# A change to a kernel

A Trainium2 kernel in raw Bass. Each change is traced through the code before it is run; then its result is given, and at the end why.

## The inputs

The reference program's inputs, by name, type and shape:

~~~text
L0_attn_x: float32 [4, 2048, 256]
L0_attn_w_qkv: float32 [768, 256]
L0_attn_w_out: float32 [256, 256]
L0_ffn_w_router: float32 [8, 256]
L0_ffn_w_gate: float32 [512, 256]
L0_ffn_w_down: float32 [8, 256, 512]
L0_c: float32 [4, 256]
L0_wmod: float32 [256, 1536]
~~~

## The kernel

This version passes the check below. Parts that the changes do not touch are left out, as marked.

~~~python
from contextlib import ExitStack
import concourse.bass as bass
from concourse import mybir
F32 = mybir.dt.float32
BF16 = mybir.dt.bfloat16
F32R = mybir.dt.float32r
I32 = mybir.dt.int32
ALU = mybir.AluOpType
ACT = mybir.ActivationFunctionType
AX_X = mybir.AxisListType.X
P = 128
D = 256
DC = D // P
H = 16
DH = D // H
HC = H // DC
VW = 32
SW = DH + 1
SPLIT = ((0, 0), (0, 1), (1, 0))
BATCH = 4
SEQ = 2048
TOK = BATCH * SEQ
TILES = TOK // P
GT = 4
GROUPS = TILES // GT
GW = GT * P
E = 8
F = 512
FC = F // P
CAP = 1280
SLOTS = E * CAP
ROW = D + 4 + D
BW = 256
BS = CAP // BW
BIG = 1.0e5
LN_EPS = 1e-5
DEN_EPS = 1e-6
NR = 29
def adaln_block(nc, x, wqkv, wo, wr, wg, wd, c, wmod, out, xe, mod_rows):
    with ExitStack() as ctx:
        def sb(name, shape, dt=F32):
            return ctx.enter_context(nc.sbuf_tensor(name, shape, dt))
        def ps(name):
            return ctx.enter_context(nc.psum_tensor(name, [P, 512], F32))
        def sem(name):
            return ctx.enter_context(nc.semaphore(name))
        X = sb("X", [P, TILES, D])
        QT = sb("QT", [P, 2, DC, GW])
        QM = sb("QM", [P, 2, 2, DC, P])
        KT = sb("KT", [P, 2, DC, GW])
        VA = sb("VA", [P, 2, GT, H, SW])
# ... lines 52 to 55 left out
        EX = sb("EX", [P, 2, GW])
        Kn = sb("Kn", [P, 2, D])
        Sbd = sb("Sbd", [P, H, VW])
        OTs = sb("OTs", [P, GT, P])
        An = sb("An", [P, H, DH])
        ATs = sb("ATs", [P, 2, DC, P], F32R)
        og = sb("og", [P, D])
        w_qkv = sb("w_qkv", [P, 2, DC, 3 * D], F32R)
        w_o = sb("w_o", [P, 2, DC, D], F32R)
        w_r = sb("w_r", [P, DC, 32])
        lgT = sb("lgT", [P, P])
        w_g = sb("w_g", [P, 2, DC, F], F32R)
# ... lines 68 to 70 left out
        MB = sb("MB", [P, BATCH, 3, D])
        ident = sb("ident", [P, P])
        tri = sb("tri", [P, 2, P])
        before = sb("before", [P, P], BF16)
# ... lines 75 to 122 left out
        with ExitStack() as attention:
            Sm = attention.enter_context(nc.sbuf_tensor("Sm", [P, 2, H, P], F32))
        QS = sb("QS", [P, 2, FC, BW], F32R)
        KS = sb("KS", [P, 2, DC, BW], F32R)
        w_d_lo = sb("w_d_lo", [P, FC, D], F32R)
        Smf = Sm[:].rearrange("p a h i -> p (a h i)")
        mod12 = Smf[0:BATCH, DC * 6 * D:(DC * 6 + 4) * D].rearrange("p (k d) -> p k d", k=4)
        tmp, sgn = (EX[0:BATCH, i, :].rearrange("p (k d) -> p k d", k=2) for i in range(2))
# ... lines 131 to 133 left out
        EXf = EX[:].rearrange("p a n -> p (a n)")
        Hf = Hrow[:].rearrange("p a t r -> p (a t r)")
        w_qkv_raw = Hf[:, 0:DC * 3 * D].rearrange("p (c n) -> p c n", c=DC)
        w_o_raw = Hf[:, DC * 3 * D:DC * 4 * D].rearrange("p (c n) -> p c n", c=DC)
        w_g_raw = h2T[:]
        hT_raw = N1[:].rearrange("p t d -> p (t d)").rearrange("p (c n) -> p c n", c=DC)
        VAf = VA[:].rearrange("p a t h w -> p (a t h w)")
# ... lines 141 to 146 left out
        WD = [[wq_flat[:, k * 1024:(k + 1) * 1024].rearrange("p (f n) -> p f n", f=FC) for k in range(2)],
              [wq_flat[:, 2048:3072].rearrange("p (f n) -> p f n", f=FC), w_d_lo[:]]]
        Xr = [Hrow[:, i // 2, (i % 2) * 2:(i % 2) * 2 + 2, :] for i in range(4)]
        Xr.append(QTf[:, 0:2 * ROW].rearrange("p (a r) -> p a r", a=2))
        XT = [a.rearrange("p (k c n) -> p k c n", k=2, c=DC)
              for a in (KS[:].rearrange("p k c n -> p (k c n)"), w_o[:].rearrange("p k c n -> p (k c n)"))]
        Ys = [EXf[:, i * 512:(i + 1) * 512].rearrange("p (a n) -> p a n", a=2) for i in range(2)]
        bs = [VAf[:, 2048 + i * 16:2064 + i * 16] for i in range(2)]
        desti = [sb(f"desti{i}", [P, 2], I32) for i in range(2)]
        PJ = [ps("PJ0"), ps("PJ1")]
        SCW = ctx.enter_context(nc.psum_tensor("SCW", [P, 2, 512], F32))
        SC = [SCW[:, k, :] for k in range(2)]
        OB = ps("OB")
        SB = ps("SB")
        MA = ps("MA")
        MD = ps("MD")
        lg_ps = PJ[1][:, P:2 * P].rearrange("p (t w) -> p t w", t=GT)
        pos_ps = MD[:, 0:GT * E].rearrange("p (t e) -> p t e", t=GT)
        x_in = [sem("x_in0"), sem("x_in1")]
        w_in = sem("w_in")
        c_in = sem("c_in")
# ... lines 168 to 185 left out
        pj_full = sem("pj_full")
        pj_read = sem("pj_read")
        phi_done = sem("phi_done")
        w_hi = sem("w_hi")
        w_lo = sem("w_lo")
        h_raw = sem("h_raw")
        h_hi = sem("h_hi")
        h_lo = sem("h_lo")
        q_masked = sem("q_masked")
        sc_full = sem("sc_full")
        sm_done = sem("sm_done")
        knt_full = sem("knt_full")
        kn_done = sem("kn_done")
# ... lines 199 to 204 left out
        rden_done = sem("rden_done")
        an_done = sem("an_done")
        at_full = sem("at_full")
        at_hi = sem("at_hi")
        at_lo = sem("at_lo")
        op_full = sem("op_full")
        og_done = sem("og_done")
        x1_done = sem("x1_done")
# ... lines 213 to 227 left out
        taken = sem("taken")
# ... lines 229 to 249 left out
        N_CONST = 16
        block = ctx.enter_context(nc.Block())
        def at_least(eng, s, n):
            if not (isinstance(n, int) and n <= 0):
                eng.wait_ge(s, n)
        def run_slots(eng, slot, early=None, early_at=1):
            for it in (-1, 0, 1):
                for j in range(8):
                    slot(it, j, it * 8 + j)
                    if early and it == -1 and j == early_at:
                        early()
            with eng.Fori(2, TILES // 8 - 1) as it:
                for j in range(8):
                    slot(it, j, 24 + j)
            for it in (TILES // 8 - 1, TILES // 8):
                for j in range(8):
                    slot(it, j, it * 8 + j)
            for j in range(2):
                slot(TILES // 8 + 1, j, TILES + 8 + j)
        def tile_ok(n):
            return 0 <= n < TILES
        def group_ok(n):
            return 0 <= n < GROUPS
        def halves(it, back):
            return (it - back) // 2 if isinstance(it, int) else (it - back) // 2
        def headslot(r):
            return [2 * r, 2 * r + 1]
        @block.sync
        def _(sp):
# ... lines 279 to 292 left out
            def leave(i, k):
                g = i * 2 + k
                sp.wait_ge(x1_done, g * GT + GT)
                sp.dma_start(out[bass.ds(g * GW, GW), :].rearrange("(t p) d -> p t d", p=P),
                             X[:, bass.ds(g * GT, GT), :]).then_inc(stored, 16)
                at_least(sp, sent[k], i * 128)
                sp.dma_start(Hrow[:, k, :, D + 4:ROW],
                             mod_rows[bass.ds(i // 2, 1), 3 * D:4 * D].unsqueeze(1).to_broadcast([P, GT, D])
                             ).then_inc(gb_in[k], 16)
            sp.wait_ge(w_lo, 2)
            for k in range(2):
                leave(0, k)
            with sp.Fori(1, GROUPS // 2) as i:
                for k in range(2):
                    leave(i, k)
            def load_wd(ep, k, n):
                if n >= 1:
                    sp.wait_ge(wd_hi, ep * 2 + k - 1)
                    sp.wait_ge(wd_lo, ep * 2 + k - 1)
                sp.dma_start(WD_raw[k].rearrange("p f n -> p (f n)"),
                             wd[bass.ds((ep * 2 + k) * P, P), :]).then_inc(wd_in[k], 16)
# ... lines 314 to 320 left out
            def load_rows(ep, s, n):
                S = ep * (2 * BS) + s
                if n >= BS:
                    sp.wait_ge(ys_done, 2 * (S - BS) + 2)
                sp.dma_start(Xr[s % BS],
                             xe[bass.ds(S * BW, BW), :].rearrange("(a p) r -> p a r", p=P)
                             ).then_inc(rows_in[s % BS], 16)
            def expert_pair(ep, n):
                for s in range(2 * BS):
                    if s % BS == 0 and not (n == 0 and s == 0):
                        load_wd(ep, s // BS, n)
                    load_rows(ep, s, 10 * n + s)
# ... lines 333 to 336 left out
        def _(pool):
# ... lines 338 to 377 left out
            def breather(k):
                pool.tensor_tensor(idle[:, k:k + 1], mhalf[:, 0:1], mhalf[:, 0:1], ALU.add).then_inc(breath, 1)
            def slot_(it, j, n):
                T = it * 8 + j
                G = it * 2 + j // 4
# ... lines 383 to 410 left out
                def send(half):
                    for t in (2 * half, 2 * half + 1):
                        for k in range(2):
                            pool.indirect_dma_start(
                                xe, bass.IndirectOffsetOnAxis(sloti[:, k, t:t + 1], 0), Hrow[:, 1 - gp, t, :], None,
                                bounds_check=SLOTS - 1, oob_is_err=False).then_inc(sent[1 - gp], 16)
# ... lines 417 to 429 left out
                def deviations(rs, vp, nm, nb, s_vp, s_pow, s_rstd, count):
                    pool.wait_ge(s_vp, count)
                    pool.tensor_tensor(rs[:], vp[:], mhalf[:], ALU.pow).then_inc(s_pow, 1)
                    pool.wait_ge(s_pow, count)
                    pool.tensor_tensor(nb[:], nm[:], rs[:], ALU.mult).then_inc(s_rstd, 1)
# ... lines 435 to 445 left out
            def down_lo(ep, k):
                pool.wait_ge(wd_hi, ep * 2 + k + 1)
                pool.tensor_tensor(WD[k][1], WD_raw[k], WD[k][0].bitcast(F32), ALU.subtract).then_inc(wd_lo, 1)
            def give_back(ep, s, n):
                S = ep * (2 * BS) + s
# ... lines 451 to 474 left out
        def _(act):
            act.dma_start(cT[:], c).then_inc(c_in, 16)
            act.dma_start(wmod_sb, wmod).then_inc(c_in, 16)
            act.wait_ge(wr_zero, 1)
            for dst, src in ((w_qkv_raw, wqkv), (w_o_raw, wo), (w_r[:, :, 0:E], wr), (w_g_raw, wg)):
                act.dma_start(dst, src).then_inc(w_in, 16)
            act.wait_ge(consts, N_CONST)
            act.dma_start(xe[:, 0:D + 4].rearrange("(p n) r -> p n r", p=P),
# ... lines 483 to 486 left out
            act.activation(saca[:, 0:DC, :], MA[:, 0:DC * BATCH].rearrange("p (a b) -> p a b", a=DC),
                           ACT.Copy).then_inc(mod_ev, 1)
            act.activation(saca[:, DC:2 * DC, :],
                           MA[:, DC * BATCH:2 * DC * BATCH].rearrange("p (a b) -> p a b", a=DC),
                           ACT.Copy, bias=1.0).then_inc(mod_ev, 1)
            act.wait_ge(w_in, 64)
            for dst, src in ((w_qkv, w_qkv_raw), (w_o, w_o_raw)):
                act.activation(dst[:, 0], src, ACT.Copy).then_inc(w_hi, 1)
            def early():
                act.activation(w_g[:, 0], w_g_raw, ACT.Copy).then_inc(w_hi, 1)
            def stage1_transposed(it, G, cidx, bcol):
                N = G + 1
                act.wait_ge(pj_full, 8 * N + 2)
                act.activation(hT_raw[:, cidx, :], PJ[cidx][:], ACT.Identity,
                               scale=saca[:, DC + cidx, bass.ds(bcol, 1)],
                               bias=saca[:, cidx, bass.ds(bcol, 1)]).then_inc(h_raw, 1)
            def stage1_hi(G):
                N = G + 1
                for cidx in range(DC):
                    act.wait_ge(h_raw, 2 * N + cidx + 1)
                    act.activation(hT[:, 0, cidx, :], hT_raw[:, cidx, :], ACT.Copy).then_inc(h_hi, 1)
            def stage1_qk(G, m, npar, n_next):
                N = G + 1
                act.wait_ge(pj_full, 8 * N + m + 3)
                if n_next == 0 and m == 0:
                    act.wait_ge(gate_fix, 5)
                if n_next >= 1 or m >= 2:
                    act.wait_ge(phi_done, 4 * N + m - 1)
                if n_next >= 2:
                    act.wait_ge(av_done, 4 * (N - 1))
                dst = QT if m < 2 else KT
                act.activation(EX[:, m % 2, :], PJ[m % 2][:], ACT.Exp)
                act.activation(dst[:, npar, m % 2, :], PJ[m % 2][:], ACT.Relu).then_inc(pj_read, 1)
            def normalise(dst, t, xt, rs, nb, s_ready):
                act.activation(dst, X[:, bass.ds(xt, 1), :].rearrange("p a d -> p (a d)"), ACT.Identity,
                               scale=rs[:, t:t + 1], bias=nb[:, t:t + 1]).then_inc(s_ready, 1)
            def ln2_norm(it, G, gn, gp):
                act.wait_ge(rstd2, G)
                if gn == GROUPS:
                    act.wait_ge(h_lo, 2 * GROUPS)
                elif gn >= 3:
                    act.wait_ge(sent[1 - gp], 128 * ((it - 1) if gp == 0 else it))
                for t in range(GT):
                    normalise(N1[:, t, :] if gn == GROUPS else Hrow[:, 1 - gp, t, 0:D], t, (G - 1) * GT + t, rs2, nb2, n2_ready)
            def ln1_norm(G, gl):
                L = G + 2
                act.wait_ge(rstd1, L + 1)
                if gl >= 1:
                    act.wait_ge(h_lo, 2 * L)
                for t in range(GT):
                    normalise(N1[:, t, :], t, L * GT + t, rs1, nb1, n1_ready)
            def take(dst, src, s_full, G):
                act.wait_ge(s_full, G - 1)
                act.activation(dst[:], src, ACT.Copy).then_inc(taken, 1)
            def next_tile_queries(T, q, gp, tp, n):
                q1, g1 = (q + 1) % 4, (gp if q < 3 else 1 - gp)
                act.wait_ge(phi_done, (T + 1 - q1) + 4)
                if n >= 1:
                    act.wait_ge(sc_full, 4 * T)
                for odd in range(2):
                    act.activation(QM[:, 1 - tp, odd], QT[:, g1, :, q1 * P:(q1 + 1) * P], ACT.Copy,
                                   scale=parity[:, odd:odd + 1]).then_inc(q_masked, 1)
            def stage1_v(G, u, npar, n_next):
                N = G + 1
                act.wait_ge(pj_full, 8 * N + u + 7)
                if n_next >= 2:
                    act.wait_ge(av_done, 4 * (N - 1))
                act.activation(VA[:, npar, 2 * u:2 * u + 2, :, 0:DH],
                               PJ[u][:].rearrange("p (t h e) -> p t h e", t=2, h=H),
                               ACT.Copy).then_inc(pj_read, 1)
            def slot_(it, j, n):
                T = it * 8 + j
                G = it * 2 + j // 4
# ... lines 560 to 602 left out
                if tile_ok(n - 1):
                    act.wait_ge(at_full, T)
                    at_least(act, op_full, T - 1)
                    act.activation(ATs[:, 0].rearrange("p c i -> p (c i)"), MA[:, 0:D], ACT.Copy).then_inc(at_hi, 1)
                if q == 2 and group_ok(gn - 1):
                    ln2_norm(it, G, gn, gp)
                if q == 3 and group_ok(gn + 2):
# ... lines 610 to 627 left out
            def hidden(ep, s, n):
                S = ep * (2 * BS) + s
# ... lines 630 to 639 left out
            def slots_hi(ep, s, n):
                S = ep * (2 * BS) + s
# ... lines 642 to 646 left out
            def down_hi(ep, k, n):
                act.wait_ge(wd_in[k], 16 * (ep + 1))
                if n >= 1:
                    act.wait_ge(y_full, (ep * 2 + k - 1) * BS)
                act.activation(WD[k][0], WD_raw[k], ACT.Copy).then_inc(wd_hi, 1)
# ... lines 652 to 671 left out
        def _(dve):
# ... lines 673 to 675 left out
            dve.wait_ge(gate_fix, 1)
            dve.tensor_scalar(parity[:, 1:2], parity[:, 0:1], -1.0, 1.0, ALU.mult, ALU.add).then_inc(dve_setup, 1)
            def early():
                for k, (dst, src) in enumerate(((w_qkv, w_qkv_raw), (w_o, w_o_raw))):
                    dve.wait_ge(w_hi, k + 1)
                    dve.tensor_tensor(dst[:, 1], src, dst[:, 0].bitcast(F32), ALU.subtract).then_inc(w_lo, 1)
                dve.wait_ge(mod_mm, 3)
                dve.tensor_copy(mod12[:, 0:2, :], SC0m[:]).then_inc(gate_fix, 1)
                dve.tensor_scalar(mod12[:, 2, :], SC1m[:, 0, :], 1.0, None, ALU.add)
                dve.tensor_copy(mod12[:, 3, :], SC1m[:, 1, :]).then_inc(gate_fix, 1)
                dve.wait_ge(gate_fix, 3)
                gate = mod12[:, 0:4:3, :]
                dve.scalar_tensor_tensor(tmp, gate, -1.0, gate, ALU.mult, ALU.max)
                dve.tensor_scalar(sgn, gate, 0.0, 2.0, ALU.is_ge, ALU.mult).then_inc(gate_fix, 1)
                dve.wait_ge(gate_fix, 4)
                dve.tensor_scalar(tmp, tmp, 0.25, None, ALU.max).then_inc(mb_ev, 1)
                dve.wait_ge(mb_ev, 1)
                dve.scalar_tensor_tensor(gate, sgn, -1.0, tmp, ALU.add, ALU.mult).then_inc(gate_fix, 1)
                dve.wait_ge(gate_fix, 5)
                dve.wait_ge(w_hi, 3)
                dve.tensor_tensor(w_g[:, 1], w_g_raw, w_g[:, 0].bitcast(F32), ALU.subtract).then_inc(w_lo, 1)
            SC0m, SC1m = (SC[k][0:BATCH, :].rearrange("p (k d) -> p k d", k=2) for k in range(2))
            def masked_scores(T, pair, tp, n):
                dve.wait_ge(sc_full, 4 * T + 2 * pair + 2)
                if pair == 0 and n >= 2:
                    dve.wait_ge(av_done, T - 1)
                o = Sm[:, tp].rearrange("p (c f) i -> p c (f i)", c=DC)[:, :, 4 * pair * P:(4 * pair + 4) * P]
                dve.tensor_tensor(o.rearrange("p c (k w) -> p c k w", k=2),
                                  SCW[:].rearrange("p k (c w) -> p c k w", c=DC),
                                  tri[:].rearrange("p k i -> p (k i)").unsqueeze(1).unsqueeze(1)
                                  .to_broadcast([P, DC, 2, 2 * P]), ALU.mult).then_inc(sm_done, 1)
            def normalise_heads(T, between):
                on = MD[:].rearrange("p (h w) -> p h w", h=H)
                dve.wait_ge(on_full, T)
                dve.tensor_scalar(den[:].unsqueeze(2), on[:, :, DH:DH + 1], DEN_EPS, None, ALU.max).then_inc(den_done, 1)
                between(False)
                dve.wait_ge(den_done, T)
                dve.reciprocal(rden[:], den[:]).then_inc(rden_done, 1)
                between()
                dve.wait_ge(rden_done, T)
                at_least(dve, at_full, T - 1)
                dve.tensor_tensor(An[:], on[:, :, 0:DH], rden[:].unsqueeze(2).to_broadcast([P, H, DH]),
                                  ALU.mult).then_inc(an_done, 1)
            def attention_lo(T):
                dve.wait_ge(at_hi, T)
                dve.tensor_tensor(ATs[:, 1].rearrange("p c i -> p (c i)"), MA[:, 0:D],
                                  ATs[:, 0].rearrange("p c i -> p (c i)").bitcast(F32),
                                  ALU.subtract).then_inc(at_lo, 1)
            def state(it, T, j):
                keep_it = carry[:].rearrange("p a b -> p (a b)")[:, bass.ds(it, 1)] if j == 7 else 1.0
                dve.wait_ge(state_full, T + 1)
                dve.scalar_tensor_tensor(Sbd[:, :, 0:SW], SB[:, 0:H * SW].rearrange("p (h w) -> p h w", h=H),
                                         keep_it, headmask[:], ALU.mult, ALU.mult).then_inc(sbd_done, 1)
            def phi(G, m, npar):
                N = G + 1
                dst = (QT if m < 2 else KT)[:, npar, m % 2, :]
                dve.wait_ge(pj_read, 6 * N + m + 1)
                dve.scalar_tensor_tensor(dst, dst, 1.0, EX[:, m % 2, :], ALU.add, ALU.min).then_inc(phi_done, 1)
            def ln_tail(st, mv, vp, nm, s_ag, s_vp, count):
                for t in range(GT):
                    dve.bn_aggr(mv[:, t, :], st[:, t, :]).then_inc(s_ag, 1)
                dve.wait_ge(s_ag, 4 * count)
                dve.tensor_scalar(nm[:].unsqueeze(2), mv[:, :, 0:1], -1.0, None, ALU.mult)
                dve.tensor_scalar(vp[:].unsqueeze(2), mv[:, :, 1:2], LN_EPS, None, ALU.add).then_inc(s_vp, 1)
            def ln1_stats(it, G, gp):
                L = G + 2
# ... lines 742 to 747 left out
            def wide(a):
                return a.unsqueeze(2).to_broadcast([P, GT, E])
            def done(ins):
                ins.then_inc(route, 1)
# ... lines 752 to 819 left out
            def place_ids(it, pg):
                row = Hrow[:, pg].rearrange("p t r -> p r t")
                dve.tensor_scalar(row[:, D + 3:D + 4, :], rk[:, 0:1, :], -1.0, float(E), ALU.mult, ALU.add)
                dve.tensor_copy(row[:, D + 2:D + 3, :], tokf[:].unsqueeze(1))
            def slot_(it, j, n):
                T = it * 8 + j
                G = it * 2 + j // 4
# ... lines 827 to 832 left out
                def between(from_q1=True):
                    if q == 1 and (not from_q1 or hold[0]):
                        return
                    k = small[0]
                    small[0] += 1
                    if group_ok(gn - 2):
                        if q == 1 and k < 13:
                            choose(G - 2, k)
                        if q == 3 and k < 9:
                            place(it, G - 2, gp, gn, k)
                if n == 1:
                    dve.wait_ge(mb_in, 32)
                if tile_ok(n):
                    masked_scores(T, 0, tp, n)
                if q == 3 and group_ok(gn - 2):
                    if gn == GROUPS + 1:
                        dve.wait_ge(last_rows, 1)
                    place_ids(it, gp)
# ... lines 851 to 856 left out
                    between()
                if tile_ok(n):
                    between()
                    masked_scores(T, 1, tp, n)
                between()
                if tile_ok(n - 1):
                    attention_lo(T)
                between()
                if stage1 and q in (1, 2):
                    phi(G, 2 * (q - 1), npar)
# ... lines 867 to 914 left out
            def slots_lo(S, par):
                dve.wait_ge(xt_hi, S + 1)
                dve.tensor_tensor(XT[par][:, 1].rearrange("p c n -> p (c n)"), PJ[par][:],
                                  XT[par][:, 0].rearrange("p c n -> p (c n)").bitcast(F32),
                                  ALU.subtract).then_inc(xt_lo, 1)
            def hidden_lo(S, par):
                for hh in range(2):
                    f = slice(2 * hh, 2 * hh + 2)
                    dve.wait_ge(hid_hi, 2 * S + hh + 1)
                    dve.tensor_tensor(hid[par][1][:, f, :], hid_raw[par][:, f, :],
                                      hid[par][0][:, f, :].bitcast(F32), ALU.subtract).then_inc(hid_lo, 1)
# ... lines 926 to 969 left out
        def _(pe):
# ... lines 971 to 982 left out
            pe.wait_ge(w_in, 64)
            pe.wait_ge(dve_setup, 2)
            pe.wait_ge(consts, N_CONST)
            def scores(T, q, gp, tp, pair):
                if isinstance(T, int) and T == 0 and pair == 0:
                    pe.wait_ge(gate_fix, 3)
                if pair == 0:
                    pe.wait_ge(q_masked, 2 * T + 2)
                at_least(pe, sm_done, 2 * T + pair)
                last = [None, None]
                for cc in range(DC):
                    for k in range(2):
                        r = 2 * pair + k
                        rows = slice(32 * r, 32 * r + 32)
                        last[k] = mm(SC[k][:, cc * 2 * P:(cc + 1) * 2 * P], KT[rows, gp, cc, q * P:(q + 1) * P],
                                     QM[rows, tp, :, cc, :], start=True, stop=True)
                for k in range(2):
                    last[k].then_inc(sc_full, 1)
            def head_rows(T, q):
                pe.wait_ge(ot_done, T)
                at_least(pe, og_done, T - 1)
                for i in range(4):
                    last = pe.transpose(MD[:, i * P:(i + 1) * P], OTs[:, i, :], ident[:])
                last.then_inc(on_full, 1)
            def key_rows(T, q, gp):
                at_least(pe, at_lo, T - 1)
                for cc in range(DC):
                    last = pe.transpose(MA[:, cc * P:(cc + 1) * P], KT[:, gp, cc, q * P:(q + 1) * P], ident[:])
                last.then_inc(knt_full, 1)
            def from_state(T, q, gp):
                at_least(pe, ot_done, T)
                at_least(pe, sbd_done, T)
                for i in range(4):
                    mm(OB[:, i * P:(i + 1) * P], Sbd[:, 4 * i:4 * i + 4, :].rearrange("p h w -> p (h w)"),
                       QT[:, gp, i // 2, q * P:(q + 1) * P], start=(i == 0), stop=False, skip_group_check=True)
            def from_tile(T, q, gp, tp, part):
                pe.wait_ge(sm_done, 2 * T + 1 + part)
                for i in (part, part + 2):
                    for a in range(4):
                        h = 4 * i + a
                        last = mm(OB[32 * a:32 * a + SW, i * P:(i + 1) * P], VA[:, gp, q, h, :], Sm[:, tp, h, :],
                                  start=False, stop=(part == 1), skip_group_check=True)
                if part == 1:
                    last.then_inc(av_done, 1)
            def add_to_state(T, q, gp, tp, j):
                pe.wait_ge(kn_done, T + 1)
                both = SB[:, 0:H * SW]
                if j == 0:
                    mm(both.rearrange("p (h w) -> p h w", h=H), ident[:], Sbd[:, :, 0:SW], start=True, stop=False,
                       skip_group_check=True)
                for cc in range(DC):
                    last = mm(SB[:, cc * HC * SW:(cc + 1) * HC * SW].rearrange("p (h w) -> p h w", h=HC),
                              Kn[:, tp, cc * P:(cc + 1) * P], VA[:, gp, q, cc * HC:(cc + 1) * HC, 0:SW],
                              start=False, stop=True, skip_group_check=True)
                last.then_inc(state_full, 1)
            def attention_columns(T, n):
                pe.wait_ge(an_done, T)
                if tile_ok(n):
                    pe.wait_ge(kn_done, T + 1)
                else:
                    pe.wait_ge(at_lo, T - 1)
                a = An[:].rearrange("p h e -> p (h e)")
                for cc in range(DC):
                    last = pe.transpose(MA[:, cc * P:(cc + 1) * P], a[:, cc * P:(cc + 1) * P], ident[:])
                last.then_inc(at_full, 1)
            def out_product(T):
                pe.wait_ge(at_lo, T)
                for cc in range(DC):
                    for i, (ap, wp) in enumerate(SPLIT):
                        last = mm(MD[:, 0:D], ATs[:, ap, cc, :], w_o[:, wp, cc, :], start=(cc + i == 0),
                                  stop=(cc == DC - 1 and i == len(SPLIT) - 1))
                last.then_inc(op_full, 1)
            def stage1_transposes(G, gn):
                N = G + 1
                pe.wait_ge(n1_ready, 4 * N + 4)
                at_least(pe, pj_read, 6 * N)
                if group_ok(gn - 2):
                    pe.wait_ge(h2t_done, 2 * (G - 2) + 2)
                for cc in range(DC):
                    for t in range(GT):
                        last = pe.transpose(PJ[cc][:, t * P:(t + 1) * P], N1[:, t, cc * P:(cc + 1) * P], ident[:])
                    last.then_inc(pj_full, 1)
            def stage1_qk(G, m):
                N = G + 1
                if isinstance(G, int) and N == 0 and m == 0:
                    pe.wait_ge(w_lo, 2)
                if m == 0:
                    pe.wait_ge(h_raw, 2 * N + 2)
                    pe.wait_ge(h_lo, 2 * N + 2)
                elif m >= 2:
                    pe.wait_ge(pj_read, 6 * N + m - 1)
                for cc in range(DC):
                    for i, (hp, wp) in enumerate(SPLIT):
                        last = mm(PJ[m % 2][:], w_qkv[:, wp, cc, m * P:(m + 1) * P], hT[:, hp, cc, :],
                                  start=(cc + i == 0), stop=(cc == DC - 1 and i == len(SPLIT) - 1))
                last.then_inc(pj_full, 1)
            def stage1_v(G, u):
                N = G + 1
                pe.wait_ge(pj_read, 6 * N + 3 + u)
                for t in range(2):
                    for cc in range(DC):
                        for i, (hp, wp) in enumerate(SPLIT):
                            last = mm(PJ[u][:, t * D:(t + 1) * D],
                                      hT[:, hp, cc, (2 * u + t) * P:(2 * u + t + 1) * P],
                                      w_qkv[:, wp, cc, 2 * D:3 * D], start=(cc + i == 0),
                                      stop=(cc == DC - 1 and i == len(SPLIT) - 1))
                last.then_inc(pj_full, 1)
            def h2_transposes(G, gn, hp):
                pe.wait_ge(h2_done, 4 * (G - 1))
                if group_ok(gn):
                    pe.wait_ge(pj_read, 6 * G + 6)
                else:
                    pe.wait_ge(h2t_done, 2 * (G - 2))
                for cc in range(DC):
                    for t in range(GT):
                        row = N1[:, t, :] if gn == GROUPS + 1 else Hrow[:, hp, t, 0:D]
                        last = pe.transpose(PJ[cc][:, t * P:(t + 1) * P], row[:, cc * P:(cc + 1) * P], ident[:])
                    last.then_inc(h2t_full, 1)
            def logits(G, stage1):
                if stage1:
                    pe.wait_ge(h_raw, 2 * (G + 1) + 2)
                pe.wait_ge(h2t_done, 2 * (G - 2) + 2)
                for cc in range(DC):
                    for t in range(GT):
                        last = mm(PJ[1][32 * t:32 * t + 32, 0:P], w_r[:, cc, :], h2T[:, cc, t * P:(t + 1) * P],
                                  start=(cc == 0), stop=(cc == DC - 1), skip_group_check=True)
                last.then_inc(lgt_full, 1)
            def logit_rows(G):
                pe.wait_ge(lgt_done, G - 1)
                pe.transpose(PJ[1][:, P:2 * P], lgT[:], ident[:]).then_inc(lg_full, 1)
            def positions(G, T, n):
                g = G - 2
                pe.wait_ge(route, NR * g + 13)
                at_least(pe, og_done, T - 1 if tile_ok(n - 2) else TILES)
                all_ = pos_ps
                mm(all_, before[:], mask[:], start=True, stop=True, skip_group_check=True)
                for t in range(GT - 1):
                    mm(all_[:, t + 1:GT, :], ones[:], mask[:, t:t + 1, :].to_broadcast([P, GT - 1 - t, E]),
                       start=False, stop=True, skip_group_check=True)
                mm(all_, ones[:], macc[:].unsqueeze(1).to_broadcast([P, GT, E]), start=False, stop=True,
                   skip_group_check=True).then_inc(pos_full, 1)
            def slot_(it, j, n):
                T = it * 8 + j
                G = it * 2 + j // 4
                gn, q, gp = n // 4, j % 4, (j // 4) % 2
                tp = j % 2
                stage1 = group_ok(gn + 1)
                if tile_ok(n):
                    scores(T, q, gp, tp, 0)
                if q == 1 and group_ok(gn - 2):
                    logit_rows(G)
                if q == 3 and group_ok(gn - 2):
                    positions(G, T, n)
                if q == 0 and group_ok(gn - 2):
                    h2_transposes(G, gn, gp)
                if tile_ok(n - 1):
                    if q == 3 and group_ok(gn - 2):
                        pe.wait_ge(taken, 2 * (G - 2) + 2)
                    head_rows(T, q)
                if tile_ok(n):
                    key_rows(T, q, gp)
                    from_state(T, q, gp)
                if stage1:
                    if q == 0:
                        stage1_transposes(G, gn)
                    elif q == 1:
                        stage1_qk(G, 0)
                    elif q == 2:
                        stage1_qk(G, 2)
                    else:
                        stage1_v(G, 0)
                if tile_ok(n):
                    scores(T, q, gp, tp, 1)
                if tile_ok(n - 1):
                    attention_columns(T, n)
                if tile_ok(n):
                    from_tile(T, q, gp, tp, 0)
                    add_to_state(T, q, gp, tp, j)
                if stage1:
                    if q == 1:
                        if group_ok(gn - 2):
                            pe.wait_ge(taken, 2 * (G - 2) + 1)
                        stage1_qk(G, 1)
                    elif q == 2:
                        stage1_qk(G, 3)
                    elif q == 3:
                        stage1_v(G, 1)
                if q == 0 and group_ok(gn - 2):
                    logits(G, stage1)
                if tile_ok(n) and q == 0:
                    from_tile(T, q, gp, tp, 1)
                if tile_ok(n - 1):
                    out_product(T)
                if tile_ok(n) and q != 0:
                    from_tile(T, q, gp, tp, 1)
            run_slots(pe, slot_)
            pe.wait_ge(route, NR * GROUPS)
            pe.wait_ge(w_lo, 3)
            def slot_columns(ep, s, n):
                S, par = ep * (2 * BS) + s, s % 2
                pe.wait_ge(rows_in[s % BS], 16 * (ep * 2 + s // BS + 1))
                if n >= 2:
                    pe.wait_ge(xt_lo, S - 1)
                for cc in range(DC):
                    for a in range(2):
                        last = pe.transpose(PJ[par][:, cc * BW + a * P:cc * BW + (a + 1) * P],
                                            Xr[s % BS][:, a, cc * P:(cc + 1) * P], ident[:])
                last.then_inc(xt_full, 1)
# ... lines 1191 to 1217 left out
            def step_b(ep, s, n, last):
                for ahead, part in ((2, slot_columns), (1, gate)):
                    if not (last and s + ahead >= 2 * BS):
                        part(*((ep, s + ahead) if s + ahead < 2 * BS else (ep + 1, s + ahead - 2 * BS)), n + ahead)
                down(ep, s, n)
# ... lines 1223 to 1232 left out
def kernel(L0_attn_x, L0_attn_w_qkv, L0_attn_w_out, L0_ffn_w_router, L0_ffn_w_gate, L0_ffn_w_down, L0_c, L0_wmod):
# ... lines 1234 to 1236 left out
    def chunked(a):
        a = np.asarray(a)
        return np.ascontiguousarray(a.reshape(DC, P, -1).transpose(1, 0, 2))
# ... lines 1240 to 1251 left out
    ins = [nc.dram_tensor(k, a.shape, F32, kind="ExternalInput").ap() for k, a in arrays.items()]
    out = nc.dram_tensor("out", (TOK, D), F32, kind="ExternalOutput").ap()
    xe = nc.dram_tensor("slot_rows", (SLOTS, ROW), F32, kind="Internal").ap()
    mod_rows = nc.dram_tensor("mod_rows", (BATCH, 4 * D), F32, kind="Internal").ap()
# ... lines 1256 to 1259 left out
~~~

## The check

Each version is built for the chip and then run in the instruction-level simulator with its race detector on. The run must end, and the outputs must be finite and agree with the reference within bounds. A version can fail by a data race, a semaphore race, a deadlock, NaN or inf, wrong values, a read of memory that it has not written, or a refusal by the build. The simulator fills memory that was never written with NaN and refuses most reads of bytes that still belong to an earlier tile. The race detector takes semaphore waits and drains, with what follows from them, as order. Queue order serves between TensorE's matmuls and transposes, except in the row-tile case below; on another engine it does not order a compute instruction's write after an earlier compute instruction's read, whatever the distance. It also counts as data races, when nothing orders them, two engines on one PSUM bank and 32-partition quadrant, reads included; two matmuls from different row tiles of one tiling mode into one bank and quadrant; and two Pool instructions in which different Q7 cores both read or both write the same 16 partitions, the cores being counted from each operand's start partition. A wait on an engine's compute instruction covers its earlier compute instructions. Most reads of SBUF or PSUM bytes last written under another tensor's name are refused, padding included.

## Change 1, to the kernel above

~~~diff
--- before.py
+++ after.py
@@ -58,10 +58,10 @@
         Sbd = sb("Sbd", [P, H, VW])
         OTs = sb("OTs", [P, GT, P])
         An = sb("An", [P, H, DH])
-        ATs = sb("ATs", [P, 2, DC, P], F32R)
+        ATs = sb("ATs", [P, DC, P])
         og = sb("og", [P, D])
         w_qkv = sb("w_qkv", [P, 2, DC, 3 * D], F32R)
-        w_o = sb("w_o", [P, 2, DC, D], F32R)
+        w_o = sb("w_o", [P, DC, D])
         w_r = sb("w_r", [P, DC, 32])
         lgT = sb("lgT", [P, P])
         w_g = sb("w_g", [P, 2, DC, F], F32R)
@@ -124,6 +124,7 @@
             Sm = attention.enter_context(nc.sbuf_tensor("Sm", [P, 2, H, P], F32))
         QS = sb("QS", [P, 2, FC, BW], F32R)
         KS = sb("KS", [P, 2, DC, BW], F32R)
+        VS = sb("VS", [P, 2, DC, BW], F32R)
         w_d_lo = sb("w_d_lo", [P, FC, D], F32R)
         Smf = Sm[:].rearrange("p a h i -> p (a h i)")
         mod12 = Smf[0:BATCH, DC * 6 * D:(DC * 6 + 4) * D].rearrange("p (k d) -> p k d", k=4)
@@ -134,7 +135,6 @@
         EXf = EX[:].rearrange("p a n -> p (a n)")
         Hf = Hrow[:].rearrange("p a t r -> p (a t r)")
         w_qkv_raw = Hf[:, 0:DC * 3 * D].rearrange("p (c n) -> p c n", c=DC)
-        w_o_raw = Hf[:, DC * 3 * D:DC * 4 * D].rearrange("p (c n) -> p c n", c=DC)
         w_g_raw = h2T[:]
         hT_raw = N1[:].rearrange("p t d -> p (t d)").rearrange("p (c n) -> p c n", c=DC)
         VAf = VA[:].rearrange("p a t h w -> p (a t h w)")
@@ -149,19 +149,17 @@
         Xr = [Hrow[:, i // 2, (i % 2) * 2:(i % 2) * 2 + 2, :] for i in range(4)]
         Xr.append(QTf[:, 0:2 * ROW].rearrange("p (a r) -> p a r", a=2))
         XT = [a.rearrange("p (k c n) -> p k c n", k=2, c=DC)
-              for a in (KS[:].rearrange("p k c n -> p (k c n)"), w_o[:].rearrange("p k c n -> p (k c n)"))]
+              for a in (KS[:].rearrange("p k c n -> p (k c n)"), VS[:].rearrange("p k c n -> p (k c n)"))]
         Ys = [EXf[:, i * 512:(i + 1) * 512].rearrange("p (a n) -> p a n", a=2) for i in range(2)]
         bs = [VAf[:, 2048 + i * 16:2064 + i * 16] for i in range(2)]
         desti = [sb(f"desti{i}", [P, 2], I32) for i in range(2)]
         PJ = [ps("PJ0"), ps("PJ1")]
-        SCW = ctx.enter_context(nc.psum_tensor("SCW", [P, 2, 512], F32))
-        SC = [SCW[:, k, :] for k in range(2)]
+        SCW = ctx.enter_context(nc.psum_tensor("SCW", [P, 4, 512], F32))
+        MA, MD, *SC = (SCW[:, k, :] for k in range(4))
         OB = ps("OB")
         SB = ps("SB")
-        MA = ps("MA")
-        MD = ps("MD")
         lg_ps = PJ[1][:, P:2 * P].rearrange("p (t w) -> p t w", t=GT)
-        pos_ps = MD[:, 0:GT * E].rearrange("p (t e) -> p t e", t=GT)
+        pos_ps = PJ[1][:, 0:GT * E].rearrange("p (t e) -> p t e", t=GT)
         x_in = [sem("x_in0"), sem("x_in1")]
         w_in = sem("w_in")
         c_in = sem("c_in")
@@ -192,7 +190,7 @@
         h_hi = sem("h_hi")
         h_lo = sem("h_lo")
         q_masked = sem("q_masked")
-        sc_full = sem("sc_full")
+        sc_full = [sem("sc_full01"), sem("sc_full23")]
         sm_done = sem("sm_done")
         knt_full = sem("knt_full")
         kn_done = sem("kn_done")
@@ -205,8 +203,7 @@
         rden_done = sem("rden_done")
         an_done = sem("an_done")
         at_full = sem("at_full")
-        at_hi = sem("at_hi")
-        at_lo = sem("at_lo")
+        at_done = sem("at_done")
         op_full = sem("op_full")
         og_done = sem("og_done")
         x1_done = sem("x1_done")
@@ -299,7 +296,7 @@
                 sp.dma_start(Hrow[:, k, :, D + 4:ROW],
                              mod_rows[bass.ds(i // 2, 1), 3 * D:4 * D].unsqueeze(1).to_broadcast([P, GT, D])
                              ).then_inc(gb_in[k], 16)
-            sp.wait_ge(w_lo, 2)
+            sp.wait_ge(w_lo, 1)
             for k in range(2):
                 leave(0, k)
             with sp.Fori(1, GROUPS // 2) as i:
@@ -476,7 +473,7 @@
             act.dma_start(cT[:], c).then_inc(c_in, 16)
             act.dma_start(wmod_sb, wmod).then_inc(c_in, 16)
             act.wait_ge(wr_zero, 1)
-            for dst, src in ((w_qkv_raw, wqkv), (w_o_raw, wo), (w_r[:, :, 0:E], wr), (w_g_raw, wg)):
+            for dst, src in ((w_qkv_raw, wqkv), (w_o[:], wo), (w_r[:, :, 0:E], wr), (w_g_raw, wg)):
                 act.dma_start(dst, src).then_inc(w_in, 16)
             act.wait_ge(consts, N_CONST)
             act.dma_start(xe[:, 0:D + 4].rearrange("(p n) r -> p n r", p=P),
@@ -490,8 +487,7 @@
                            MA[:, DC * BATCH:2 * DC * BATCH].rearrange("p (a b) -> p a b", a=DC),
                            ACT.Copy, bias=1.0).then_inc(mod_ev, 1)
             act.wait_ge(w_in, 64)
-            for dst, src in ((w_qkv, w_qkv_raw), (w_o, w_o_raw)):
-                act.activation(dst[:, 0], src, ACT.Copy).then_inc(w_hi, 1)
+            act.activation(w_qkv[:, 0], w_qkv_raw, ACT.Copy).then_inc(w_hi, 1)
             def early():
                 act.activation(w_g[:, 0], w_g_raw, ACT.Copy).then_inc(w_hi, 1)
             def stage1_transposed(it, G, cidx, bcol):
@@ -542,7 +538,8 @@
                 q1, g1 = (q + 1) % 4, (gp if q < 3 else 1 - gp)
                 act.wait_ge(phi_done, (T + 1 - q1) + 4)
                 if n >= 1:
-                    act.wait_ge(sc_full, 4 * T)
+                    act.wait_ge(sc_full[0], 2 * T)
+                    act.wait_ge(sc_full[1], 2 * T)
                 for odd in range(2):
                     act.activation(QM[:, 1 - tp, odd], QT[:, g1, :, q1 * P:(q1 + 1) * P], ACT.Copy,
                                    scale=parity[:, odd:odd + 1]).then_inc(q_masked, 1)
@@ -603,7 +600,7 @@
                 if tile_ok(n - 1):
                     act.wait_ge(at_full, T)
                     at_least(act, op_full, T - 1)
-                    act.activation(ATs[:, 0].rearrange("p c i -> p (c i)"), MA[:, 0:D], ACT.Copy).then_inc(at_hi, 1)
+                    act.activation(ATs[:].rearrange("p c i -> p (c i)"), MA[:, 0:D], ACT.Copy).then_inc(at_done, 1)
                 if q == 2 and group_ok(gn - 1):
                     ln2_norm(it, G, gn, gp)
                 if q == 3 and group_ok(gn + 2):
@@ -676,9 +673,8 @@
             dve.wait_ge(gate_fix, 1)
             dve.tensor_scalar(parity[:, 1:2], parity[:, 0:1], -1.0, 1.0, ALU.mult, ALU.add).then_inc(dve_setup, 1)
             def early():
-                for k, (dst, src) in enumerate(((w_qkv, w_qkv_raw), (w_o, w_o_raw))):
-                    dve.wait_ge(w_hi, k + 1)
-                    dve.tensor_tensor(dst[:, 1], src, dst[:, 0].bitcast(F32), ALU.subtract).then_inc(w_lo, 1)
+                dve.wait_ge(w_hi, 1)
+                dve.tensor_tensor(w_qkv[:, 1], w_qkv_raw, w_qkv[:, 0].bitcast(F32), ALU.subtract).then_inc(w_lo, 1)
                 dve.wait_ge(mod_mm, 3)
                 dve.tensor_copy(mod12[:, 0:2, :], SC0m[:]).then_inc(gate_fix, 1)
                 dve.tensor_scalar(mod12[:, 2, :], SC1m[:, 0, :], 1.0, None, ALU.add)
@@ -692,20 +688,20 @@
                 dve.wait_ge(mb_ev, 1)
                 dve.scalar_tensor_tensor(gate, sgn, -1.0, tmp, ALU.add, ALU.mult).then_inc(gate_fix, 1)
                 dve.wait_ge(gate_fix, 5)
-                dve.wait_ge(w_hi, 3)
+                dve.wait_ge(w_hi, 2)
                 dve.tensor_tensor(w_g[:, 1], w_g_raw, w_g[:, 0].bitcast(F32), ALU.subtract).then_inc(w_lo, 1)
             SC0m, SC1m = (SC[k][0:BATCH, :].rearrange("p (k d) -> p k d", k=2) for k in range(2))
             def masked_scores(T, pair, tp, n):
-                dve.wait_ge(sc_full, 4 * T + 2 * pair + 2)
+                dve.wait_ge(sc_full[pair], 2 * T + 2)
                 if pair == 0 and n >= 2:
                     dve.wait_ge(av_done, T - 1)
                 o = Sm[:, tp].rearrange("p (c f) i -> p c (f i)", c=DC)[:, :, 4 * pair * P:(4 * pair + 4) * P]
                 dve.tensor_tensor(o.rearrange("p c (k w) -> p c k w", k=2),
-                                  SCW[:].rearrange("p k (c w) -> p c k w", c=DC),
+                                  SCW[:, 2 * pair:2 * pair + 2, :].rearrange("p k (c w) -> p c k w", c=DC),
                                   tri[:].rearrange("p k i -> p (k i)").unsqueeze(1).unsqueeze(1)
                                   .to_broadcast([P, DC, 2, 2 * P]), ALU.mult).then_inc(sm_done, 1)
             def normalise_heads(T, between):
-                on = MD[:].rearrange("p (h w) -> p h w", h=H)
+                on = MD.rearrange("p (h w) -> p h w", h=H)
                 dve.wait_ge(on_full, T)
                 dve.tensor_scalar(den[:].unsqueeze(2), on[:, :, DH:DH + 1], DEN_EPS, None, ALU.max).then_inc(den_done, 1)
                 between(False)
@@ -716,11 +712,6 @@
                 at_least(dve, at_full, T - 1)
                 dve.tensor_tensor(An[:], on[:, :, 0:DH], rden[:].unsqueeze(2).to_broadcast([P, H, DH]),
                                   ALU.mult).then_inc(an_done, 1)
-            def attention_lo(T):
-                dve.wait_ge(at_hi, T)
-                dve.tensor_tensor(ATs[:, 1].rearrange("p c i -> p (c i)"), MA[:, 0:D],
-                                  ATs[:, 0].rearrange("p c i -> p (c i)").bitcast(F32),
-                                  ALU.subtract).then_inc(at_lo, 1)
             def state(it, T, j):
                 keep_it = carry[:].rearrange("p a b -> p (a b)")[:, bass.ds(it, 1)] if j == 7 else 1.0
                 dve.wait_ge(state_full, T + 1)
@@ -844,6 +835,7 @@
                     dve.wait_ge(mb_in, 32)
                 if tile_ok(n):
                     masked_scores(T, 0, tp, n)
+                    masked_scores(T, 1, tp, n)
                 if q == 3 and group_ok(gn - 2):
                     if gn == GROUPS + 1:
                         dve.wait_ge(last_rows, 1)
@@ -857,10 +849,7 @@
                     between()
                 if tile_ok(n):
                     between()
-                    masked_scores(T, 1, tp, n)
                 between()
-                if tile_ok(n - 1):
-                    attention_lo(T)
                 between()
                 if stage1 and q in (1, 2):
                     phi(G, 2 * (q - 1), npar)
@@ -983,29 +972,31 @@
             pe.wait_ge(w_in, 64)
             pe.wait_ge(dve_setup, 2)
             pe.wait_ge(consts, N_CONST)
-            def scores(T, q, gp, tp, pair):
-                if isinstance(T, int) and T == 0 and pair == 0:
+            def scores(T, q, gp, tp):
+                if isinstance(T, int) and T == 0:
                     pe.wait_ge(gate_fix, 3)
-                if pair == 0:
-                    pe.wait_ge(q_masked, 2 * T + 2)
-                at_least(pe, sm_done, 2 * T + pair)
-                last = [None, None]
+                pe.wait_ge(q_masked, 2 * T + 2)
+                at_least(pe, sm_done, 2 * T)
+                at_least(pe, og_done, T - 1)
+                at_least(pe, at_done, T - 1)
                 for cc in range(DC):
-                    for k in range(2):
-                        r = 2 * pair + k
+                    for r in range(4):
                         rows = slice(32 * r, 32 * r + 32)
-                        last[k] = mm(SC[k][:, cc * 2 * P:(cc + 1) * 2 * P], KT[rows, gp, cc, q * P:(q + 1) * P],
-                                     QM[rows, tp, :, cc, :], start=True, stop=True)
-                for k in range(2):
-                    last[k].then_inc(sc_full, 1)
-            def head_rows(T, q):
+                        last = mm(SCW[:, r, cc * 2 * P:(cc + 1) * 2 * P], KT[rows, gp, cc, q * P:(q + 1) * P],
+                                  QM[rows, tp, :, cc, :], start=True, stop=True)
+                        if cc == DC - 1:
+                            last.then_inc(sc_full[r // 2], 1)
+            def head_rows(T, n):
                 pe.wait_ge(ot_done, T)
-                at_least(pe, og_done, T - 1)
+                if tile_ok(n):
+                    pe.wait_ge(sm_done, 2 * T + 1)
+                else:
+                    pe.wait_ge(og_done, T - 1)
                 for i in range(4):
                     last = pe.transpose(MD[:, i * P:(i + 1) * P], OTs[:, i, :], ident[:])
                 last.then_inc(on_full, 1)
             def key_rows(T, q, gp):
-                at_least(pe, at_lo, T - 1)
+                pe.wait_ge(sm_done, 2 * T + 1)
                 for cc in range(DC):
                     last = pe.transpose(MA[:, cc * P:(cc + 1) * P], KT[:, gp, cc, q * P:(q + 1) * P], ident[:])
                 last.then_inc(knt_full, 1)
@@ -1040,17 +1031,15 @@
                 if tile_ok(n):
                     pe.wait_ge(kn_done, T + 1)
                 else:
-                    pe.wait_ge(at_lo, T - 1)
+                    pe.wait_ge(at_done, T - 1)
                 a = An[:].rearrange("p h e -> p (h e)")
                 for cc in range(DC):
                     last = pe.transpose(MA[:, cc * P:(cc + 1) * P], a[:, cc * P:(cc + 1) * P], ident[:])
                 last.then_inc(at_full, 1)
             def out_product(T):
-                pe.wait_ge(at_lo, T)
+                pe.wait_ge(at_done, T)
                 for cc in range(DC):
-                    for i, (ap, wp) in enumerate(SPLIT):
-                        last = mm(MD[:, 0:D], ATs[:, ap, cc, :], w_o[:, wp, cc, :], start=(cc + i == 0),
-                                  stop=(cc == DC - 1 and i == len(SPLIT) - 1))
+                    last = mm(MD[:, 0:D], ATs[:, cc, :], w_o[:, cc, :], start=(cc == 0), stop=(cc == DC - 1))
                 last.then_inc(op_full, 1)
             def stage1_transposes(G, gn):
                 N = G + 1
@@ -1065,7 +1054,7 @@
             def stage1_qk(G, m):
                 N = G + 1
                 if isinstance(G, int) and N == 0 and m == 0:
-                    pe.wait_ge(w_lo, 2)
+                    pe.wait_ge(w_lo, 1)
                 if m == 0:
                     pe.wait_ge(h_raw, 2 * N + 2)
                     pe.wait_ge(h_lo, 2 * N + 2)
@@ -1089,6 +1078,8 @@
                 last.then_inc(pj_full, 1)
             def h2_transposes(G, gn, hp):
                 pe.wait_ge(h2_done, 4 * (G - 1))
+                if gn >= 3:
+                    pe.wait_ge(taken, 2 * (G - 2))
                 if group_ok(gn):
                     pe.wait_ge(pj_read, 6 * G + 6)
                 else:
@@ -1113,7 +1104,8 @@
             def positions(G, T, n):
                 g = G - 2
                 pe.wait_ge(route, NR * g + 13)
-                at_least(pe, og_done, T - 1 if tile_ok(n - 2) else TILES)
+                if group_ok(n // 4 + 1):
+                    pe.wait_ge(pj_read, 6 * (G + 1) + 4)
                 all_ = pos_ps
                 mm(all_, before[:], mask[:], start=True, stop=True, skip_group_check=True)
                 for t in range(GT - 1):
@@ -1128,36 +1120,36 @@
                 tp = j % 2
                 stage1 = group_ok(gn + 1)
                 if tile_ok(n):
-                    scores(T, q, gp, tp, 0)
+                    scores(T, q, gp, tp)
                 if q == 1 and group_ok(gn - 2):
                     logit_rows(G)
                 if q == 3 and group_ok(gn - 2):
                     positions(G, T, n)
                 if q == 0 and group_ok(gn - 2):
                     h2_transposes(G, gn, gp)
-                if tile_ok(n - 1):
-                    if q == 3 and group_ok(gn - 2):
-                        pe.wait_ge(taken, 2 * (G - 2) + 2)
-                    head_rows(T, q)
                 if tile_ok(n):
-                    key_rows(T, q, gp)
                     from_state(T, q, gp)
                 if stage1:
-                    if q == 0:
-                        stage1_transposes(G, gn)
-                    elif q == 1:
+                    if q == 1:
                         stage1_qk(G, 0)
                     elif q == 2:
                         stage1_qk(G, 2)
-                    else:
+                    elif q == 3:
                         stage1_v(G, 0)
+                if tile_ok(n - 1):
+                    head_rows(T, n)
                 if tile_ok(n):
-                    scores(T, q, gp, tp, 1)
+                    key_rows(T, q, gp)
+                    from_tile(T, q, gp, tp, 0)
+                    add_to_state(T, q, gp, tp, j)
+                if stage1 and q == 0:
+                    stage1_transposes(G, gn)
                 if tile_ok(n - 1):
                     attention_columns(T, n)
                 if tile_ok(n):
-                    from_tile(T, q, gp, tp, 0)
-                    add_to_state(T, q, gp, tp, j)
+                    from_tile(T, q, gp, tp, 1)
+                if tile_ok(n - 1):
+                    out_product(T)
                 if stage1:
                     if q == 1:
                         if group_ok(gn - 2):
@@ -1166,18 +1158,14 @@
                     elif q == 2:
                         stage1_qk(G, 3)
                     elif q == 3:
+                        if group_ok(gn - 2):
+                            pe.wait_ge(taken, 2 * (G - 2) + 2)
                         stage1_v(G, 1)
                 if q == 0 and group_ok(gn - 2):
                     logits(G, stage1)
-                if tile_ok(n) and q == 0:
-                    from_tile(T, q, gp, tp, 1)
-                if tile_ok(n - 1):
-                    out_product(T)
-                if tile_ok(n) and q != 0:
-                    from_tile(T, q, gp, tp, 1)
             run_slots(pe, slot_)
             pe.wait_ge(route, NR * GROUPS)
-            pe.wait_ge(w_lo, 3)
+            pe.wait_ge(w_lo, 2)
             def slot_columns(ep, s, n):
                 S, par = ep * (2 * BS) + s, s % 2
                 pe.wait_ge(rows_in[s % BS], 16 * (ep * 2 + s // BS + 1))
~~~

### Trace

**Step 1. Hunks in order.**
- `ATs` becomes [P, DC, P] F32, and `w_o` becomes [P, DC, D] F32.
- New SBUF tensor `VS`; `w_o_raw` goes; `XT[1]` moves from `w_o` to `VS`.
- `SCW` grows to 4 banks, with `MA, MD, SC[0], SC[1]` as banks 0 to 3. `pos_ps` moves from `MD` to `PJ[1]`.
- `sc_full` becomes two semaphores. `at_hi`/`at_lo` become `at_done`.
- `w_lo` and `w_hi` thresholds drop by one in SP, DVE and PE. `wo` loads straight into `w_o`.
- DVE: both `masked_scores` come early, and `attention_lo` goes.
- PE: one `scores` over four banks; new waits in `head_rows`, `key_rows`, `attention_columns`, `h2_transposes`, `positions`; an fp32 `out_product`; a new slot order.

**Step 2. PSUM and SBUF space.** Banks: PJ 2 + SCW 4 + OB 1 + SB 1 = 8, which fits exactly. SBUF: ATs loses 1024 B and w_o loses 2048 B. `Sm` is 16384 B, scoped, and before the change its space was reused by QS 8192 + KS 4096 + w_d_lo 4096 = 16384. VS adds 4096, so the net is +1024 B. The printed tensors plus the usual sizes of the hidden ones come to about 198 KB of about 208 KiB; small hidden constants prevent a full sum. Growth is small.

**Step 3. Does VS meet old bytes?** VS now lies over `Sm`. `slots_lo` reads `XT[par][:, 0]` after `xt_hi`, so the ACT part writes it first under its own name. That write is held by `xt_full`, from PE's `slot_columns`, issued after every `from_tile` read of `Sm`. A wait on a PE instruction covers the earlier ones. Closed by `last.then_inc(xt_full, 1)`; the ACT body is not printed.

**Step 4. Startup weights.** `w_o[:]` has the [P, 2, 256] shape of the former raw view. PE waits `w_in, 64` before its slots. w_hi: w_qkv 1, w_g 2. w_lo: w_qkv 1, w_g 2. DVE waits w_hi 1 and 2; PE waits w_lo 1 and 2; SP waits w_lo 1 before overwriting `Hrow`, after the last raw reader there. Counts agree. Hidden waits on w_lo or w_hi cannot be checked.

**Step 5. Scores into four banks.** For T=0, `gate_fix, 3` covers DVE's reads of SC0m and SC1m. Bank MA also held the mod results read by ACT with `mod_ev`. Is that read ordered? `q_masked, 2` comes from later ACT instructions, so it covers them. For T=1, at_done and og_done thresholds are 0; slot 0 wrote MA only through `key_rows(0)`, and PE waited `kn_done, 1` in `add_to_state`. MD got only scores(0), whose reader is covered by `sm_done, 2`. For T=9: `sm_done 18` covers both reads of tile 8. `at_done 8` covers ACT's MA read in slot 8, and `og_done 8` covers the read of `out_product(8)`. All four banks are free.

**Step 6. Row tiles.** Row group r always writes bank r, so different row tiles never share a bank within one `scores`. The Trainium skill's PSUM page makes two row tiles in one bank × quadrant a collision; that does not arise here. Later full-array transposes into MA and MD wait `sm_done, 2T+1`.

**Step 7. sc_full counts.** At cc=1, r=0 and 1 add to sc_full[0], r=2 and 3 to sc_full[1]: 2 per tile each. Tile T ends at 2T+2, DVE's threshold. ACT's `2 * T` on both means tile T-1 finished, which frees QM[1-tp]. Both increments are needed for each threshold, so no partial set meets a wait.

**Step 8. MA and MD within slot T.** DVE pair 0 reads SCW[:, 0:2], giving sm_done 2T+1. `head_rows` and `key_rows` wait for that. `attention_columns` waits an_done T and kn_done T+1 before rewriting MA. `out_product` waits at_done T, which follows at_full T and an_done T, so DVE's reads of MD are done. At n=64, `head_rows` waits og_done 63 and columns wait at_done 63. Every reader has a wait.

**Step 9. Positions in PJ[1].** At q3, group N=G+1: pj_read after m=3 is 6N+4, exactly `6 * (G + 1) + 4`. The logit rows sharing the bank were taken before `stage1_qk(G, 1)`. For gn=15 to 17 only `route, NR*g+13` stands; choosing uses the taken logits, so the read precedes it through DVE, though that line is hidden. Next writers: `stage1_v(G, 1)` waits `taken, 2*(G-2)+2`; `h2_transposes` at gn≥3 waits `2*(G-2)`, the total after group G-3. `start=True` clears the bank's bits, with no group open there.

**Step 10. Removed og_done wait at the tail.** PE no longer waits og_done 64 in `positions`. Can expert matmuls hit MD while `out_product(64)` is read? PE waits `route, NR * GROUPS`. Routing of the last group depends on its normalised x1 rows, which need og. The data path orders it, through partly hidden lines.

**Step 11. Two early masked_scores.** Pair 1 writes Sm[tp] after the pair 0 wait `av_done, T-1`, which covers tile T-2 on the same engine. `from_tile` waits 2T+1 and 2T+2. The number of `between()` calls is unchanged, so choose and place keep their 13 and 9 steps.

**Step 12. Cycles.** Slot T: PE scores needs og_done T-1 and at_done T-1. The at copy for T-1 is in ACT's slot T-1. The og instruction is hidden; if it sat after `masked_scores(T, 0)` on DVE, a cycle would form. In q0 `stage1_transposes` moved after `add_to_state`, which waits kn_done; an ACT order with the transposed read before Kn would also cycle. In q1, `stage1_qk(G, 0)` now waits h_lo before `head_rows`, and `out_product` now precedes `stage1_qk(G, 1)`. At q3, positions needs ACT's m=3 read before ACT takes positions. Those orders are in left-out `slot_` lines, and nothing printed closes a cycle.

**Step 13. Operands and reuse.** `out_product` has F32 on both sides, K=128, N=256: one bank, legal. `MA` and `MD` as access patterns slice as before. VA, KT and Sm readers still precede `av_done`, as `add_to_state` runs before `from_tile(…, 1)`. ATs is rewritten only after `op_full, T-1`. `DC` matmuls cover all 256 features.

**Step 14. Weighing.** No printed fault was found. The riskiest new access is `scores` writing MA and MD, closed by `at_least(pe, og_done, T - 1)` and `at_least(pe, at_done, T - 1)`. The main remaining risk is a deadlock through the hidden ACT and DVE slot order. The forecast is that the version passes.

Verdict before the run: it passes the check (chance of passing: 70 in 100).

### Result

The version failed with a data race.

~~~text
RaceCondition: Single-core race (core 0)
READ(VA) without proper synchronization with prior op WRITE(VA) which is Activation instruction #31, but this READ is only synchronized with Activation instructions through #30.
Prior Instruction I-1504 : ACT Activation wait:S[pj_full]>=7 out=[dt.float32@VA_set:[[2176, 128], [17, 32], [1, 16]]] in=[dt.float32@PJ0_set:[[512, 128], [1, 512]], 0, 1, 0] func=ActivationFunctionType.Copy  update:S[pj_read]++1
Current Instruction I-5920 :  PE Matmult wait:S[sm_done]>=1 out=[dt.float32@OB_set:[[512, 17], [1, 128]]] in=[dt.float32@Sm_set:[[4096, 128], [1, 128]], dt.float32@VA_set:[[2176, 128], [1, 17]]] start_tensor_calc=False stop_tensor_calc=False tile_size=(128, 32) tile_position=(0, 0) 
~~~

## Trying a fix

The writer is ACT's `stage1_v` at N=0, u=0: pj_full 8*0+0+7 = 7, filling VA for group 0. The reader is PE's first `from_tile(0, ..., 0)` matmul: sm_done 2*0+1 = 1. PE has ACT only through #30; the write is #31. Before the change, slot 0 ran `stage1_transposes` ahead of both VA readers, and its `at_least(pe, pj_read, 6 * N)`, N=1, covered all six reads of group 0, both VA writes included. The change moved that call after `add_to_state`. At n=4 the same wait, pj_read 12, also moves behind the VA readers; from gn=2 `h2_transposes` still waits `6 * G + 6`. A wait for pj_read 6*G+6 at q=0 before `from_tile` orders these reads, and also serves `add_to_state` and the group's later tiles. Waiting there keeps the new order.

~~~diff
--- before.py
+++ after.py
@@ -1141,4 +1141,6 @@
                 if tile_ok(n):
                     key_rows(T, q, gp)
+                    if q == 0:
+                        pe.wait_ge(pj_read, 6 * G + 6)
                     from_tile(T, q, gp, tp, 0)
                     add_to_state(T, q, gp, tp, j)
~~~

The sixth pj_read of each group is ACT's second VA write, and the wait covers ACT's earlier write too, so tiles 0 and 4 are ordered before their first VA reads. The count equals the one in `h2_transposes`, which PE already waits for earlier in the slot, so a new cycle is unlikely. No space changes. The remaining risk is a second race or a deadlock further on, through the left-out ACT and DVE slot order. Chance of passing: 82 in 100.

The patched version passed the check.

The pass confirms that the race is gone and that no deadlock or second race followed; the patched version was not run on a chip. The patch cures the fault. The forecast's "already waits for earlier in the slot" holds only from gn=2: at gn 0 and 1 `h2_transposes` is not called. From gn=2 the new wait repeats that one. Group 1's need for it was not tested alone. At gn 0 and 1 it puts `from_tile` and `add_to_state` after both V copies of the group, as the wait in `stage1_transposes` did before the change.

## Why change 1 failed

The rule is that an ACT write and a PE read of the same bytes must be ordered by semaphore waits and drains, with what follows from them. The check states it, and the Trainium skill's architecture page calls unsynchronised access by independent engines a real hazard, so a chip could multiply by stale V. Before the change, the `pj_read` wait inside `stage1_transposes` protected these reads, although that call is about the PJ banks and never touches VA.

The trace in hindsight. Step 12 went wrong. It notes that "in q0 `stage1_transposes` moved after `add_to_state`", but tests the move only for cycles and never lists the waits that moved with it.

Step 13 then says "VA, KT and Sm readers still precede `av_done`". That settles when VA may be overwritten, and leaves open whether it has been filled. Step 11 likewise names only the `sm_done` counts for `from_tile`.

Walking PE's waits up to slot 0 would have shown it: the highest `pj_read` wait so far is 4, from `stage1_v(-1, 1)`, while the V copies raise the count to 5 and 6. Whether another wait, such as `q_masked` in `scores`, also covered those copies turned on left-out ACT lines; the message shows that none covered the first one.

Step 5 has a false sentence that did not cause the failure: "slot 0 wrote MA only through `key_rows(0)`". In the changed code `scores(0)` writes bank MA too, as bank 0 of `SCW`, and the `sm_done` waits cover its reader.

Step 14 therefore passed over a fault that the printed lines point to, and its forecast of a pass was wrong. Its main risk, a deadlock, was not the failure; the patched version ran to its end.

To carry over. When a block of matmuls or transposes moves past another block on TensorE, list the semaphore waits inside it and check, at the first and last groups as well as in between, whether the blocks now ahead of it relied on them for another engine's writes or reads.
